# A change to a kernel

A Trainium2 kernel in raw Bass for eight cores. Each change is traced through the code before it is run; then its result is given, and at the end why.

## The inputs

From the reference program:

~~~python
kernel_name = 'mk_seq_preln_d1_jaxref_1024_a7b6de'
def setup_inputs(seed: int = 0):
    np.random.seed(seed)
    _w = jnp.asarray
    def _L0_attn_setup():
        import jax, jax.numpy as jnp
        import numpy as np
        D_MODEL = 1024
        NUM_HEADS = 16
        D_K = D_MODEL // NUM_HEADS
        THETA = 10000.0
        def _rope(x, positions):
            d = x.shape[-1]
            inv_freq = THETA ** (-jnp.arange(0, d, 2, dtype=jnp.float32) / d)
            ang = positions[:, :, None].astype(jnp.float32) * inv_freq[None, None, :]
            cos = jnp.cos(ang)[:, None, :, :]
            sin = jnp.sin(ang)[:, None, :, :]
            x1 = x[..., 0::2]
            x2 = x[..., 1::2]
            r1 = x1 * cos - x2 * sin
            r2 = x1 * sin + x2 * cos
            out = jnp.stack([r1, r2], axis=-1).reshape(x.shape)
            return out
        key = jax.random.key(seed)
        k1, k2, k3 = jax.random.split(key, 3)
        B, S = (4, 2048)
        x = jax.random.normal(k1, (B, S, D_MODEL), dtype=jnp.float32)
        W_qkv = jax.random.normal(k2, (3 * D_MODEL, D_MODEL), dtype=jnp.float32) * (1.0 / np.sqrt(D_MODEL))
        W_o = jax.random.normal(k3, (D_MODEL, D_MODEL), dtype=jnp.float32) * (1.0 / np.sqrt(D_MODEL))
        return {'x': x, 'W_qkv': W_qkv, 'W_o': W_o}
    _L0_attn_in = _L0_attn_setup()
    def _L0_ffn_setup():
        import jax, jax.numpy as jnp
        import numpy as np
        B, S, D, H, E = (64, 1024, 1024, 64, 8)
        EPS = 1e-05
        key = jax.random.key(seed)
        ks = jax.random.split(key, 8)
        x = jax.random.normal(ks[0], (B, S, D), jnp.float32)
        return {'x': x, 'ln_g': jnp.ones((D,), jnp.float32), 'ln_b': jnp.zeros((D,), jnp.float32), 'bn_g': jnp.ones((D,), jnp.float32), 'bn_b': jnp.zeros((D,), jnp.float32), 'bn_mean': jax.random.normal(ks[1], (D,), jnp.float32) * 0.01, 'bn_var': jnp.ones((D,), jnp.float32), 'Wr': jax.random.normal(ks[2], (D, E), jnp.float32) * 0.02, 'br': jnp.zeros((E,), jnp.float32), 'W_down': jax.random.normal(ks[3], (E, D, H), jnp.float32) * 0.02, 'b_down': jnp.zeros((E, H), jnp.float32), 'W_up': jax.random.normal(ks[4], (E, H, D), jnp.float32) * 0.02, 'b_up': jnp.zeros((E, D), jnp.float32)}
    _L0_ffn_in = _L0_ffn_setup()
    _d = {
        "L0_attn_x": _L0_attn_in["x"],
        "L0_attn_W_qkv": _L0_attn_in["W_qkv"],
        "L0_attn_W_o": _L0_attn_in["W_o"],
        "L0_ffn_ln_g": _L0_ffn_in["ln_g"],
        "L0_ffn_ln_b": _L0_ffn_in["ln_b"],
        "L0_ffn_bn_g": _L0_ffn_in["bn_g"],
        "L0_ffn_bn_b": _L0_ffn_in["bn_b"],
        "L0_ffn_bn_mean": _L0_ffn_in["bn_mean"],
        "L0_ffn_bn_var": _L0_ffn_in["bn_var"],
        "L0_ffn_Wr": _L0_ffn_in["Wr"],
        "L0_ffn_br": _L0_ffn_in["br"],
        "L0_ffn_W_down": _L0_ffn_in["W_down"],
        "L0_ffn_b_down": _L0_ffn_in["b_down"],
        "L0_ffn_W_up": _L0_ffn_in["W_up"],
        "L0_ffn_b_up": _L0_ffn_in["b_up"],
    }
    _x0 = _d["L0_attn_x"]
    _d["L0_attn_x"] = jax.random.normal(jax.random.fold_in(jax.random.key(seed), 1), (32, 2048, 1024), dtype=_x0.dtype)
    del _x0
    return _d
~~~

## The kernel

This version passes the check below. Parts that the changes do not touch are left out, as marked.

~~~python
import numpy as np
import concourse.bass as bass
import concourse.mybir as mybir
from concourse.bass_utils import run_bass_kernel_spmd
F32 = mybir.dt.float32
BF16 = mybir.dt.bfloat16
U32 = mybir.dt.uint32
AF = mybir.ActivationFunctionType
ALU = mybir.AluOpType
AX = mybir.AxisListType
D = 1024
NH = 16
DK = 64
NE = 8
HE = 64
THETA = 10000.0
EPS = 1e-5
CSHIFT = 24.0
NCORES = 8
DC = D // 128
NPAIR = NH // 2
VW = 192 * NPAIR
PERM64 = []
for _blk in range(2):
    PERM64 += [2 * (16 * _blk + j) for j in range(16)]
# ... lines 26 to 31 stand in the diff
    STEPS = [(p, qb, j) for p in range(NPAIR) for qb in range(NQB)
             for j in range(4 * qb + 4)]
    NS = len(STEPS)
    SPP = NS // NPAIR
# ... lines 36 to 45 stand in the diff
        return STEPS[i][2] == 4 * STEPS[i][1] + 3
    def group(s, i):
        return s * NG + STEPS[i][0] * NQB + STEPS[i][1]
    NDIAG = sum(diag(i) for i in range(NS))
    DIAG_AT = {i: k for k, i in enumerate(i for i in range(NS) if diag(i))}
    nc = bass.Bass("TRN2", target_bir_lowering=False)
    def dram_in(name, shape, dtype=F32):
        return nc.dram_tensor(name, shape, dtype, kind="ExternalInput").ap()
    x_hbm = dram_in("x", [BC, S, D])
    out_hbm = nc.dram_tensor("out", [BC, S, D], F32, kind="ExternalOutput").ap()
    wqk_d = dram_in("wqk", [NPAIR, 128, 2 * DC * 128])
# ... lines 57 to 60 left out
    ropeA_d = dram_in("ropeA", [128, S])
    ropeB_d = dram_in("ropeB", [128, S])
# ... lines 63 to 68 left out
    x1_d = nc.dram_tensor("x1_d", [S, D], F32).ap()
    top = [16640]
    def at(name, shape, dtype, offset):
        return nc.alloc_sbuf_tensor_at(name, shape, dtype, offset=offset)
    def sb(name, shape, dtype):
        size = int(np.prod(shape[1:])) * (2 if dtype == BF16 else 4)
        t = at(name, shape, dtype, top[0])
        top[0] += (size + 31) // 32 * 32
        return t
    uT_at = top[0]
    uT = sb("uT", [128, DC * S], BF16)
    aT = sb("aT", [128, DC * S], BF16)
    vsb_at = top[0]
# ... lines 82 to 87 stand in the diff
    u1b = [sb(f"u1b{i}", [128, D], BF16) for i in range(2)]
    zb_at = top[0]
    zb = [sb(f"zb{i}", [128, D], BF16) for i in range(2)]
    wupsel = at("wupsel", [128, D], BF16, u1b_at)
    hT = at("hT", [128, S], BF16, zb_at)
    xu = [at(f"xu{i}", [128, D], F32, uT_at + 4096 * i) for i in range(8)]
    xv = [at(f"xv{i}", [128, D], F32, vsb_at + 4096 * i) for i in range(8)]
    ident = sb("ident_s", [128, 128], BF16)
# ... lines 96 to 116 left out
    Dr = top[0]
    Er = Dr + 16384
    Fr = Er + 16384
    qk = [[at(f"qk{i}{'qk'[w]}", [128, S], BF16, Dr + 8192 * i + 4096 * w)
           for w in range(2)] for i in range(2)]
    wv = at("wvb", [128, DC * D], BF16, Dr)
    wqk = [at(f"wqkb{i}", [128, 2 * DC * 128], BF16, Er + 4096 * i) for i in range(2)]
    qks = [at(f"qks{i}", [128, 512], F32, Er + 8192 + 2048 * i) for i in range(2)]
# ... lines 125 to 131 stand in the diff
    t32 = [at(f"t32_{i}", [128, D], F32, Fr + 8192 + 4096 * i) for i in range(2)]
    acc = at("acc", [128, D], F32, Fr + 16384)
    wug = at("wug", [65, D + 4], F32, Fr + 8192)
    wdg = at("wdg", [128, DC * HE], F32, Fr + 8192 + 4608)
    assert Fr + 20480 <= nc.sbuf_usable_end, (Fr + 20480, nc.sbuf_usable_end)
    ps = nc.alloc_psum_tensor("ps", [128, 4096], F32)
    def bank(b, n=1):
        return ps[:, 512 * b:512 * (b + n)]
    def bank16(b):
        return bank(b).bitcast(BF16)
    def sem(name):
        return nc.alloc_semaphore(name)
    s_id, s_c, s_rp, s_cst, s_wo, s_gat = (
        sem(n) for n in ("ident_ld", "const_ld", "rope_ld", "const_ready", "wo_ld", "gather_ld"))
    s_wv = [sem(f"wv_ld{i}") for i in range(2)]
    s_wqk = [sem(f"wqk_ld{i}") for i in range(2)]
    s_xa = [sem(f"xa_ld{i}") for i in range(4)]
    s_xr = [sem(f"xr_ld{i}") for i in range(2)]
    s_xu = [sem(f"xu_ld{i}") for i in range(8)]
    s_xv = [sem(f"xv_ld{i}") for i in range(8)]
    s_sr = [sem(f"xr_st{i}") for i in range(2)]
    s_su = [sem(f"xu_st{i}") for i in range(8)]
    s_fin = sem("last_st")
# ... lines 155 to 162 stand in the diff
    s_rt, s_rtd, s_rta, s_rtp, s_sel, s_h, s_hev, s_y, s_yev = (
        sem(n) for n in ("route_pe", "route_dve", "route_act", "route_pool", "sel", "h_mm", "h_ev",
                         "y_mm", "y_add"))
    NCONST = 5
    RT_PE, RT_DVE = 4, 13
    def x_tile(s, t):
        if t < 8:
            return xu[t]
        if s == BC - 1:
            return xv[t - 8]
        return xu[t - 8] if t < 14 else xr[t - 14]
    def x_loaded(s, t):
        if t < 8:
            return s_xu[t], 16 * (2 * s + 1 if t < 6 else s + 1)
        if s == BC - 1:
            return s_xv[t - 8], 16
        return (s_xu[t - 8], 16 * (2 * s + 2)) if t < 14 else (s_xr[t - 14], 16 * (9 * s + 1))
    def x1_stored(s, t):
        if t < 8:
            return s_su[t], 16 * (2 * s + 1 if t < 6 else s + 1)
        return (s_su[t - 8], 16 * (2 * s + 2)) if t < 14 else (s_sr[t - 14], 16 * (9 * s + 1))
    def y_loaded(q, t):
# ... lines 185 to 199 stand in the diff
                ins = e.transpose(dst[:, c * 128:(c + 1) * 128],
                                  src[:, c * 128:(c + 1) * 128], ident[:, :])
            return ins
        def tr(n):
            e.wait_ge(s_u1, n + 1)
            if n >= 2:
                e.wait_ge(s_u1T, n - 1)
            transposes(bank16(6 + n % 2), u1b[n % 2]).then_inc(s_tr, 1)
        def vmm(n):
# ... lines 209 to 211 left out
            if n >= 2:
                e.wait_ge(s_vev, n - 1)
            if t < 2 and n >= NT:
                e.wait_ge(s_x1, n - 1)
            for c in range(DC):
                if t == 0 and c % 4 == 0:
                    e.wait_ge(s_wv[c // 4], 32 * (n // NT + 1))
                for nb in range(2):
                    ins = e.matmul(bank(o + nb),
                                   uT[:, c * S + t * 128:c * S + (t + 1) * 128],
                                   wv[:, c * D + nb * 512:c * D + (nb + 1) * 512],
                                   start=(c == 0), stop=(c == DC - 1),
                                   skip_group_check=True)
            ins.then_inc(s_vmm, 1)
        def qkmm(m, lo, hi, b):
            p, k = (m % NTIL) // TPP, m % TPP
            P = m // TPP
            qb, w = k // 2, k % 2
            for c in range(lo, hi):
                ins = e.matmul(bank(b),
                               wqk[P % 2][:, (w * DC + c) * 128:(w * DC + c + 1) * 128],
                               uT[:, c * S + qb * 512:c * S + qb * 512 + 512],
                               start=(c == 0), stop=(c == DC - 1))
            if hi == DC:
                ins.then_inc(s_qk, 1)
        def scores(s, i):
            p, qb, j = STEPS[i]
            I = s * NS + i
            sg = max(0, j - 4 * qb) * 128
            if I >= 2:
                e.wait_ge(s_exp, I - 1)
            e.wait_ge(s_rope, s * NTIL + p * TPP + 2 * qb + 2)
            for h in range(2):
                r = slice(64 * h, 64 * h + 64)
                ins = e.matmul(bank(2 * (I % 2) + h)[:, sg:512],
                               qk[p % 2][1][r, j * 128:(j + 1) * 128],
# ... lines 248 to 268 stand in the diff
            e.wait_ge(s_norm, s * NG + (NPAIR - 1) * NQB + t // 4 + 1)
            if t == 0:
                e.wait_ge(s_wo, 64 * (s + 1))
            if t >= 2:
                e.wait_ge(s_x1, n - 1)
            for c in range(DC):
                for nb in range(2):
                    ins = e.matmul(bank(o + nb),
                                   aT[:, c * S + t * 128:c * S + (t + 1) * 128],
                                   wo[:, c * D + nb * 512:c * D + (nb + 1) * 512],
                                   start=(c == 0), stop=(c == DC - 1),
                                   skip_group_check=True)
            ins.then_inc(s_womm, 1)
        def ztr(n):
# ... lines 283 to 285 left out
            if n % NT == 0:
                e.wait_ge(s_pvev, 2 * (n // NT + 1) * NG)
            transposes(bank16(4 + n % 2), zb[n % 2]).then_inc(s_ztr, 1)
        def route_sum(q):
# ... lines 290 to 292 left out
            for c in range(DC):
                ins = e.matmul(bank(4)[:, c:c + 1], acc[:, c * 128:(c + 1) * 128],
                               ones[:, 0:1], start=True, stop=True, skip_group_check=True)
            ins.then_inc(s_rt, 1)
        def route_logits(q):
            e.wait_ge(s_rtd, RT_DVE * q + 2)
            for c in range(DC):
                ins = e.matmul(bank(5)[0:1, 0:NE], zbn[:, c:c + 1],
                               wr[:, c * NE:(c + 1) * NE],
                               start=(c == 0), stop=(c == DC - 1))
            ins.then_inc(s_rt, 1)
        def route_spread(q):
            e.wait_ge(s_rtd, RT_DVE * q + 8)
            e.matmul(bank(4)[:, 0:2], ones[0:1, :], rows[0:1, 32:34],
                     start=True, stop=True).then_inc(s_rt, 1)
        def route_bias(q):
            e.wait_ge(s_gat, 32 * (q + 1))
            for c in range(DC):
                ins = e.matmul(bank(5)[0:HE, 0:1], wdg[:, c * HE:(c + 1) * HE],
                               cols[:, DC + c:DC + c + 1],
                               start=(c == 0), stop=(c == DC - 1))
            ins.then_inc(s_rt, 1)
        def hmm(q, tb):
            g = q * NQB + tb
            if tb == 0:
                e.wait_ge(s_rtd, RT_DVE * (q + 1))
            if tb >= 2:
                e.wait_ge(s_hev, g - 1)
            for c in range(DC):
                ins = e.matmul(bank(4 + tb % 2)[0:HE, :], wdsel[:, c * HE:(c + 1) * HE],
                               aT[:, c * S + tb * 512:c * S + tb * 512 + 512],
                               start=(c == 0), stop=(c == DC - 1))
            ins.then_inc(s_h, 1)
        def ymm(q, x, b):
            t, nb = x // 2, x % 2
            if x == 0:
                e.wait_ge(s_hev, (q + 1) * NQB)
                e.wait_ge(s_sel, 2 * (q + 1))
            e.matmul(bank(b), hT[0:97, t * 128:(t + 1) * 128],
                     wupsel[0:97, nb * 512:(nb + 1) * 512],
                     start=True, stop=True).then_inc(s_y, 1)
        e.wait_ge(s_id, 16)
        tr(0)
        for s in range(BC):
            q = s - 1
            for t in range(NT):
# ... lines 339 to 342 left out
                if q >= 0:
# ... lines 344 to 353 left out
                    if t == 9:
                        for tb in range(NQB):
                            hmm(q, tb)
            e.wait_ge(s_wqk[(s * NPAIR) % 2], 16 * ((s * NPAIR) // 2 + 1))
            e.wait_ge(s_u1T, (s + 1) * NT)
            for k in range(TPP):
                m = s * NTIL + k
# ... lines 361 to 394 stand in the diff
                    ztr(s * NT + t - 3)
                if s + 1 < BC and t == NT - 2:
                    tr((s + 1) * NT)
        q = BC - 1
        for t in range(13, NT):
            ztr(q * NT + t)
        route_sum(q)
# ... lines 402 to 404 left out
        for tb in range(NQB):
            hmm(q, tb)
        for x in range(2 * NT):
            if x >= 4:
                e.wait_ge(s_yev, 32 * q + x - 3)
            ymm(q, x, 4 + x % 4)
    def scalar_program(e):
# ... lines 412 to 419 left out
        def vev(n):
            t = n % NT
            e.wait_ge(s_vmm, n + 1)
            dst = (vsb[:, t * VW:(t + 1) * VW].rearrange("p (g b c) -> p g b c", b=3, c=64)
                   [:, :, 0:3:2, :])
            src = bank(2 * (n % 2), 2).rearrange("p (g b c) -> p g b c", b=2, c=64)
            e.copy(dst, src).then_inc(s_vev, 1)
# ... lines 427 to 438 left out
        def zev(n):
            t = n % NT
            e.wait_ge(s_ztr, n + 1)
            dst = (aT[:, :].rearrange("p (c q) -> p c q", q=S)
# ... lines 443 to 449 left out
        def hev(q, tb):
            g = q * NQB + tb
# ... lines 452 to 454 left out
            e.activation(hT[0:HE, tb * 512:(tb + 1) * 512], bank(4 + tb % 2)[0:HE, :],
                         AF.Relu, bias=bdsel[:, 0:1]).then_inc(s_hev, 1)
# ... lines 457 to 464 left out
        for s in range(BC):
            q = s - 1
            for t in range(NT):
# ... lines 468 to 476 left out
                    zev(q * NT + 13 + t)
                if q >= 0 and t == 9:
                    for tb in range(NQB):
                        hev(q, tb)
            for i in range(NS):
                p, qb, j = STEPS[i]
                I = s * NS + i
# ... lines 484 to 490 stand in the diff
                        e.wait_ge(s_sel, 2 * s)
                src = bank(2 * (I % 2), 2).rearrange("p (h f) -> p h f", h=2)[:, :, sg:512]
                dst = PT[I % NPT][:, :].rearrange("p (h f) -> p h f", h=2)[:, :, sg:512]
                e.activation(dst, src, AF.Exp, bias=-CSHIFT, scale=0.125).then_inc(s_exp, 1)
            for t in range(NT):
                n = s * NT + t
                if t >= 3:
# ... lines 498 to 501 left out
                if s + 1 < BC and t >= NT - 4 and t < NT - 1:
                    rstd1((s + 1) * NT + t - (NT - 4))
        q = BC - 1
# ... lines 505 to 508 left out
        for tb in range(NQB):
            hev(q, tb)
    def vector_program(e):
# ... lines 512 to 523 left out
        def evac1(n):
            t, s1 = n % NT, n // NT
            e.wait_ge(s_tr, n + 1)
            if t == 0 and s1 > 0:
                e.wait_ge(s_t, n - 2)
                for i in range(8):
                    e.wait_ge(s_su[i], 16 * (2 * s1 if i < 6 else s1))
            dst = (uT[:, :].rearrange("p (c q) -> p c q", q=S)
                   [:, :, t * 128:(t + 1) * 128])
            src = bank16(6 + n % 2).rearrange("p (c f) -> p c f", f=128)
            e.tensor_copy(dst, src).then_inc(s_u1T, 1)
# ... lines 535 to 563 stand in the diff
                        ).then_inc(s_rb, 1)
        def x1add(s, t):
            n = s * NT + t
            x = x_tile(s, t)
            e.wait_ge(s_womm, n + 1)
            e.wait_ge(*x_loaded(s, t))
            e.tensor_add(x[:, :], bank(2 * (n % 2), 2), x[:, :]).then_inc(s_x1, 1)
        def stats2(s, t):
# ... lines 572 to 575 left out
            e.bn_stats(st6b[n % 2][:, 6:12], x[:, 512:1024]).then_inc(s_bn2, 1)
            e.wait_ge(s_bn2, n + 1)
            e.bn_aggr(mv2[n % 2][:, :], st6b[n % 2][:, :]).then_inc(s_st2, 1)
        def norm2(s, t):
            n = s * NT + t
            e.wait_ge(s_rs2, n + 1)
            if n >= 2:
                e.wait_ge(s_zb, n - 1)
# ... lines 584 to 590 stand in the diff
            b = RT_DVE * q
            e.wait_ge(s_rt, RT_PE * q + 1)
            e.scalar_tensor_tensor(zbn[:, :], bank(4)[:, 0:DC], 1.0 / S, gA[:, :],
                                   ALU.mult, ALU.mult).then_inc(s_rtd, 1)
            e.wait_ge(s_rtd, b + 1)
            e.tensor_add(zbn[:, :], zbn[:, :], gB[:, :]).then_inc(s_rtd, 1)
        def route_softmax(q):
            b = RT_DVE * q
            e.wait_ge(s_rt, RT_PE * q + 2)
            e.tensor_add(rows[0:1, 0:8], bank(5)[0:1, 0:NE], br[:, :]).then_inc(s_rtd, 1)
# ... lines 601 to 614 left out
        def route_rows(q):
            b = RT_DVE * q
            e.wait_ge(s_rt, RT_PE * q + 3)
            e.tensor_copy(gi[:, :], bank(4)[:, 0:2]).then_inc(s_rtd, 1)
# ... lines 619 to 623 left out
        def select_down(q):
# ... lines 625 to 631 left out
            e.tensor_add(bdsel[:, :], bank(5)[0:HE, 0:1],
                         wug[0:HE, D:D + 1]).then_inc(s_rtd, 1)
        def select_up(q):
            e.wait_ge(s_rtp, 2 * (q + 1))
            e.wait_ge(s_rtd, RT_DVE * q + 12)
            e.tensor_copy(wupsel[0:65, :], wug[0:65, 0:D]).then_inc(s_sel, 1)
            e.wait_ge(s_sel, 2 * q + 1)
            e.tensor_sub(wupsel[96:97, :], wug[64:65, 0:D], wupsel[64:65, :]
                         ).then_inc(s_sel, 1)
# ... lines 641 to 647 stand in the diff
            else:
                to = x_tile(q, t)
            e.tensor_add(to[:, h], bank(b), to[:, h]).then_inc(s_yev, 1)
        e.memset(epsc[:, 0:1], EPS)
        e.memset(epsc[:, 1:2], EPS * EPS).then_inc(s_cst, 1)
        e.memset(vsb[:, :].rearrange("p (t b c) -> p t b c", b=3, c=64)[:, :, 1:2, :],
                 1.0).then_inc(s_cst, 1)
# ... lines 655 to 670 left out
        for s in range(BC):
# ... lines 672 to 687 left out
                    if t == 7:
                        route_rows(q)
                    if t == 8:
                        select_down(q)
            if s == 0:
                e.wait_ge(s_rp, 32)
            for k in range(TPP):
# ... lines 695 to 714 stand in the diff
                    evac1(n1)
                x1add(s, t)
                stats2(s, t)
                if t >= 1:
                    norm2(s, t - 1)
                if s + 1 < BC:
                    if t == NT - 4:
# ... lines 722 to 729 left out
        q = BC - 1
# ... lines 731 to 736 left out
        for x in range(2 * NT):
            yadd(q, x, 4 + x % 4)
    def gpsimd_program(e):
        def load_wqk(P):
            e.dma_start(out=wqk[P % 2][:, :], in_=wqk_d[P % NPAIR]).then_inc(s_wqk[P % 2], 16)
# ... lines 742 to 745 left out
        def load_wv(c):
            e.dma_start(out=wv[:, c * 2048:(c + 1) * 2048],
                        in_=wv_d[:, c * 2048:(c + 1) * 2048]).then_inc(s_wv[c // 2], 16)
        def rope_mul(m):
            qb = (m % TPP) // 2
            e.wait_ge(s_qkev, m + 1)
            e.tensor_mul(qks[m % 2][:, :], qks[m % 2][:, :],
                         ropeB[:, qb * 512:qb * 512 + 512]).then_inc(s_rmul, 1)
        def rope_add(m):
            p, k = (m % NTIL) // TPP, m % TPP
            qb, w = k // 2, k % 2
            e.wait_ge(s_rmul, m + 1)
            e.tensor_add(qk[p % 2][w][:, qb * 512:qb * 512 + 512],
                         t1b[m % 2][:, :], qks[m % 2][:, :]).then_inc(s_rope, 1)
        def mask(s, i):
            p, qb, j = STEPS[i]
            I = s * NS + i
            sg = (j - 4 * qb) * 128
            e.wait_ge(s_exp, I + 1)
            blk = PT[I % NPT][:, :].rearrange("p (h f) -> p h f", h=2)[:, :, sg:sg + 128]
            e.affine_select(blk, blk, pattern=[[0, 2], [1, 128]], compare_op=ALU.is_ge,
                            fill=0.0, base=0, channel_multiplier=-1).then_inc(s_msk, 1)
        def normalise(G):
            p, qb = (G % NG) // NQB, G % NQB
            e.wait_ge(s_rb, G + 1)
            e.tensor_mul(aT[:, p * S + qb * 512:p * S + qb * 512 + 512],
                         nrm[G % 2][:, :], rb[G % 2][:, :]).then_inc(s_norm, 1)
# ... lines 773 to 790 left out
        def clear_hidden(q):
            e.wait_ge(s_acc, (q + 1) * NT)
            e.wait_ge(s_ztr, (q + 1) * NT)
            e.memset(hT[64:128, :], 1.0).then_inc(s_rtp, 1)
        def clear_up(q):
            if q + 1 < BC:
                e.wait_ge(s_tr, (q + 1) * NT + 15)
            e.memset(wupsel[64:128, :], 0.0).then_inc(s_rtp, 1)
            e.wait_ge(s_rtp, 2 * (q + 1))
        for c in range(4):
            load_wv(c)
        load_wqk(0)
        load_wqk(1)
        for s in range(BC):
            q = s - 1
            if q >= 0:
                e.wait_ge(s_womm, s * NT)
                load_wqk(s * NPAIR)
                load_wqk(s * NPAIR + 1)
                clear_hidden(q)
                gather(q)
                clear_up(q)
            else:
                e.wait_ge(s_rp, 32)
# ... lines 815 to 841 stand in the diff
                    e.wait_ge(s_s, (s + 1) * NS)
                    load_wv(2)
                if s + 1 < BC and t == 5:
                    load_wv(3)
        q = BC - 1
        clear_hidden(q)
        gather(q)
        clear_up(q)
    def sync_program(e):
# ... lines 851 to 856 stand in the diff
        def load_x(s, t):
# ... lines 858 to 864 stand in the diff
            elif s > 0:
                e.wait_ge(*y_stored(s - 1, t))
            e.dma_start(out=x_tile(s, t)[:, :], in_=x_hbm[s, t * 128:(t + 1) * 128, :]
                        ).then_inc(x_loaded(s, t)[0], 16)
        def store_x1(s, t):
            e.wait_ge(s_x1, s * NT + t + 1)
            e.dma_start(out=x1_d[t * 128:(t + 1) * 128, :], in_=x_tile(s, t)[:, :]
# ... lines 872 to 881 left out
        def store_y(q, t):
            e.wait_ge(s_yev, 2 * q * NT + 2 * t + 2)
            e.dma_start(out=out_hbm[q, t * 128:(t + 1) * 128, :], in_=xr[t % 2][:, :]
                        ).then_inc(s_sr[t % 2], 16)
        def store_last(t):
            e.wait_ge(s_yev, 2 * (BC - 1) * NT + 2 * t + 2)
            e.dma_start(out=out_hbm[BC - 1, t * 128:(t + 1) * 128, :],
                        in_=x_tile(BC - 1, t)[:, :]).then_inc(s_fin, 16)
# ... lines 890 to 895 left out
        for s in range(BC):
# ... lines 897 to 913 left out
            if s + 1 < BC:
# ... lines 915 to 919 left out
            if s + 1 < BC:
# ... lines 921 to 929 left out
        for i in range(2):
            e.wait_ge(s_sr[i], 16 * 9 * (BC - 1))
# ... lines 932 to 938 left out
def _host_weights(W_qkv, W_o, ln_g, ln_b, bn_g, bn_b, bn_mean, bn_var,
                  Wr, br, W_down, b_down, W_up, b_up, S):
    import ml_dtypes
    d = {}
    wqk = np.empty((NPAIR, 128, 2, DC, 128), np.float32)
    for p in range(NPAIR):
        for w in range(2):
            rows = np.concatenate([W_qkv[w * D + (2 * p) * 64 + PERM64],
                                   W_qkv[w * D + (2 * p + 1) * 64 + PERM64]], axis=0)
            wqk[p, :, w] = rows.reshape(128, DC, 128).transpose(2, 1, 0)
    d["wqk"] = wqk.reshape(NPAIR, 128, 2 * DC * 128)
# ... lines 950 to 960 left out
    pos = np.arange(S, dtype=np.float64)
    inv = THETA ** (-np.arange(0, DK, 2, dtype=np.float64) / DK)
    A64 = np.empty((64, S), np.float64)
    B64 = np.empty((64, S), np.float64)
    for blk in range(2):
        pair = np.arange(16 * blk, 16 * blk + 16)
        ang = pos[None, :] * inv[pair][:, None]
# ... lines 968 to 983 left out
def kernel(L0_attn_x, L0_attn_W_qkv, L0_attn_W_o, L0_ffn_ln_g, L0_ffn_ln_b,
# ... lines 985 to 987 left out
    Bfull, S, _ = L0_attn_x.shape
    B_core = Bfull // NCORES
    nc = build_program(B_core, S)
    shared = _host_weights(
        L0_attn_W_qkv, L0_attn_W_o, L0_ffn_ln_g, L0_ffn_ln_b, L0_ffn_bn_g,
        L0_ffn_bn_b, L0_ffn_bn_mean, L0_ffn_bn_var, L0_ffn_Wr, L0_ffn_br,
        L0_ffn_W_down, L0_ffn_b_down, L0_ffn_W_up, L0_ffn_b_up, S)
# ... lines 995 to 999 left out
~~~

## The check

Each version is built for the chip and then run in the instruction-level simulator with its race detector on. The run must end, and the outputs must be finite and agree with the reference within bounds. A version can fail by a data race, a semaphore race, a deadlock, NaN or inf, wrong values, a read of memory that it has not written, or a refusal by the build. The simulator fills memory that was never written with NaN and refuses most reads of bytes that still belong to an earlier tile.

## Change 1, to the kernel above

~~~diff
--- before.py
+++ after.py
@@ -26,6 +26,117 @@
     PERM64 += [2 * (16 * _blk + j) + 1 for j in range(16)]
 PERM64 = np.array(PERM64)
 SHUF16 = list(range(16, 32)) + list(range(16))
+def plan_attention(steps, npair, nqb, npt):
+    SLOT, EXP0, LATE, MASK = 512, 240, 900, 3300
+    COPY, REST, QKEV, YEV = 3230, 7200, 6700, 3300
+    MAXP, PVMAX, RDY, HOLD, SPAN = 4, 3, 100, 2, 234
+    LAGMAX, FORCE, AHEAD = 5, 3, 0
+    ns = len(steps)
+    def width(i):
+        return 512 - 128 * max(0, steps[i][2] - 4 * steps[i][1])
+    def diag(i):
+        return steps[i][2] >= 4 * steps[i][1]
+    def last(i):
+        return steps[i][2] == 4 * steps[i][1] + 3
+    items = []
+    for n, r in enumerate(range(nqb, npair * nqb)):
+        items.append(("P", r))
+        if n % 2 == 1:
+            items.append(("Y", n // 2))
+    items += [("Y", y) for y in range((npair - 1) * nqb // 2, 16)]
+    slots = {"P": 16, "Y": 2}
+    total = sum(slots[k] for k, _ in items)
+    work = [0]
+    for i in range(ns):
+        work.append(work[-1] + EXP0 + 4 * width(i))
+    pe = act = dve = free = ready = 0
+    exp_end, usable, read = {}, {}, {}
+    nxt = cur = pos = did = it = 0
+    prev, rest = [], None
+    firsts, proj, ends, border, rests = [], [], {}, {}, {}
+    while nxt < ns or prev or cur < len(items) or rest is not None:
+        until = 1e15
+        if it < ns:
+            if it >= 2:
+                pe = max(pe, exp_end[it - 2] + 200)
+            pe += width(it)
+            begin = max(act, pe + LATE)
+            if it >= npt:
+                begin = max(begin, read[it - npt] + LATE)
+            act = begin + EXP0 + 4 * width(it)
+            exp_end[it] = act
+            usable[it] = act + (MASK if diag(it) else 200)
+            until = act - width(min(it + 1, ns - 1)) - LATE
+        burst = ended = None
+        near = (HOLD and nxt < ns and not any(last(x) for x in prev)
+                and any(last(x) for x in range(nxt, min(nxt + HOLD, ns))))
+        if cur < len(items) and pe >= ready - RDY:
+            n = slots[items[cur][0]]
+            behind = int(work[min(it + 1, ns)] * total / (SPAN * 2370.0)) + 1 - did
+            lim = n // 2 if pos < n // 2 else n
+            if near and it < ns and lim == n:
+                lim -= 1
+            tail = sum(width(x) for x in prev)
+            k = 0
+            while pos + k < lim and k < MAXP and (
+                    it >= ns or behind > k
+                    or (pe + SLOT * (k + 1) + tail <= until and behind - k > -AHEAD)):
+                k += 1
+            if k:
+                burst = (cur, pos, pos + k)
+                pe += SLOT * k
+                did += k
+                pos += k
+                if pos == n:
+                    ended = (items[cur][0], pe)
+                    ends[it] = cur
+                    cur += 1
+                    pos = 0
+        done = None
+        for k in prev:
+            pe += width(k)
+            read[k] = pe
+            if last(k):
+                done = (k, pe)
+        rests[it] = []
+        if done:
+            if rest is not None:
+                dve += REST
+                rests[it].append((rest[0], True))
+            dve = max(dve, done[1] + LATE) + COPY
+            free = dve + 300
+            border[it] = done[0]
+            rest = (done[0], it)
+        if ended:
+            dve = max(dve, ended[1] + LATE) + (QKEV if ended[0] == "P" else YEV)
+            ready = dve + 300
+        elif rest is not None and rest[1] < it:
+            left = 99
+            if cur < len(items):
+                left = slots[items[cur][0]] - pos
+            if left >= 7 or it - rest[1] >= 6 or it >= ns or pe < ready:
+                dve = max(dve, pe) + REST
+                rests[it].append((rest[0], False))
+                rest = None
+        now = []
+        while nxt < ns and nxt < it and len(now) < PVMAX:
+            j = steps[nxt][2]
+            if (now and last(now[-1])) or (j == 0 and nxt and nxt - 1 not in read):
+                break
+            ok = max(usable[nxt], free if j == 0 else 0)
+            if it - nxt < npt - FORCE:
+                if ok > pe + RDY:
+                    break
+                if it - nxt < LAGMAX and it < ns and pe + 2 * width(nxt) > until:
+                    break
+            pe = max(pe, ok) + width(nxt)
+            now.append(nxt)
+            nxt += 1
+        firsts.append(now)
+        proj.append(burst)
+        prev = now
+        it += 1
+    return items, firsts, proj, ends, border, rests
 def build_program(BC, S):
     NT = S // 128
     NQB = S // 512
@@ -36,10 +147,21 @@
     NG = NPAIR * NQB
     TPP = 2 * NQB
     NTIL = NPAIR * TPP
-    LAG = 4
-    NPT = 6
-    FILL = (3, 3, 2, 0, 0)
-    assert SPP >= 5 * TPP and NT == 16
+    NPT = 8
+    assert NT == 16 and NQB == 4
+    ITEMS, FIRSTS, PROJ, ENDS, BORDER, RESTS = plan_attention(STEPS, NPAIR, NQB, NPT)
+    NIT = len(FIRSTS)
+    PHASE = {}
+    for _f in FIRSTS:
+        if _f:
+            _o = (max(PHASE.values(), default=-1) + 1)
+            PHASE.update({_i: _o for _i in _f})
+    FLIP = {i: o % 2 for i, o in PHASE.items()}
+    NPROJ = [sum(k == "P" for k, _ in ITEMS[:n]) for n in range(len(ITEMS) + 1)]
+    NUP = [n - m for n, m in enumerate(NPROJ)]
+    ENDED_AT = {ITEMS[c]: it for it, c in ENDS.items()}
+    LAST_P = ENDED_AT[("P", NPAIR * NQB - 1)]
+    REST_AT = {i: it for it, v in RESTS.items() for i, _ in v}
     def diag(i):
         return STEPS[i][2] >= 4 * STEPS[i][1]
     def last(i):
@@ -82,6 +204,7 @@
     vsb = sb("vsb", [128, NT * VW], BF16)
     ropeA = sb("ropeA_s", [128, S], F32)
     ropeB = sb("ropeB_s", [128, S], F32)
+    xa_at = top[0]
     xa = [sb(f"xa{i}", [128, D], F32) for i in range(2)]
     xr = [sb(f"xr{i}", [128, D], F32) for i in range(2)]
     u1b_at = top[0]
@@ -125,7 +248,9 @@
     t1b = [at(f"t1b{i}", [128, 512], F32, Er + 12288 + 2048 * i) for i in range(2)]
     wo = at("wob", [128, DC * D], BF16, Er)
     wdsel = at("wdsel", [128, DC * HE], BF16, Er + 8192)
-    PT = [at(f"PT{i}", [128, 1024], BF16, Fr + 2048 * i) for i in range(NPT)]
+    PT = [at(f"PT{i}", [128, 1024], BF16, Fr + 2048 * i) for i in range(6)]
+    PT += [at(f"PT{6 + i}", [128, 1024], BF16, xa_at + 2048 * i) for i in range(2)]
+    pvy = at("pvy", [128, 512], F32, xa_at + 4096)
     nrm = [at(f"nrm{i}", [128, 512], F32, Fr + 12288 + 2048 * i) for i in range(2)]
     rb = [at(f"rb{i}", [128, 512], F32, Fr + 16384 + 2048 * i) for i in range(2)]
     xa += [at(f"xa{2 + i}", [128, D], F32, Fr + 4096 * i) for i in range(2)]
@@ -155,8 +280,9 @@
     s_bn, s_st1, s_ln1, s_rs1, s_u1, s_tr, s_u1T, s_vmm, s_vev = (
         sem(n) for n in ("bn_a", "stats1", "ln1", "rstd1", "u1", "tr", "u1T", "vmm", "vev"))
     s_qk, s_qkev, s_rmul, s_rope = (sem(n) for n in ("qk_mm", "qk_ev", "rope_mul", "rope"))
-    s_s, s_exp, s_msk, s_pva, s_pvb, s_pvev, s_rc, s_rb, s_norm = (
-        sem(n) for n in ("s_mm", "exp", "mask", "pv_mmA", "pv_mmB", "pv_ev", "l_rcp", "l_rb", "norm"))
+    s_s, s_exp, s_msk, s_pvf, s_pv, s_pvev, s_sum, s_rc, s_rb, s_norm, s_half = (
+        sem(n) for n in ("s_mm", "exp", "mask", "pv_first", "pv_second", "pv_ev", "l_sum", "l_rcp",
+                         "l_rb", "norm", "proj_half"))
     s_womm, s_x1, s_bn2, s_st2, s_ln2, s_rs2, s_t, s_zb, s_acc, s_ztr, s_zT = (
         sem(n) for n in ("wo_mm", "x1", "bn_b", "stats2", "ln2", "rstd2", "t32", "zb", "acc",
                          "ztr", "zT"))
@@ -185,15 +311,6 @@
         return s_xr[t % 2], 16 * (9 * q + 2 + t // 2)
     def y_stored(q, t):
         return s_sr[t % 2], 16 * (9 * q + 2 + t // 2)
-    def y_at(i):
-        p, l = i // SPP, i % SPP
-        if p < NPAIR - 1 and l % 10 == 9:
-            return 4 * p + l // 10
-        if p == NPAIR - 1 and l % 5 == 4 and l < 20:
-            return 4 * p + l // 5
-        return None
-    def job(i):
-        return i // 5 if 0 <= i < 5 * TPP * (NPAIR - 1) else None
     def tensor_program(e):
         def transposes(dst, src):
             for c in range(DC):
@@ -248,21 +365,84 @@
                                qk[p % 2][0][r, qb * 512 + sg:qb * 512 + 512],
                                start=True, stop=True)
             ins.then_inc(s_s, 1)
-        def pv(s, i, h, s_done):
+        def pv_first(s, i):
             p, qb, j = STEPS[i]
             I = s * NS + i
             sg = max(0, j - 4 * qb) * 128
-            x = 2 * group(s, i) + h
             e.wait_ge(s_exp, I + 1)
             if diag(i):
                 e.wait_ge(s_msk, s * NDIAG + DIAG_AT[i] + 1)
-            if j == 0 and x >= 3:
-                e.wait_ge(s_pvev, x - 2)
-            e.matmul(bank(4 + x % 3)[:, sg:512],
-                     vsb[:, j * VW + p * 192 + 64 * h:j * VW + p * 192 + 64 * h + 128],
-                     PT[I % NPT][:, 512 * h + sg:512 * h + 512],
-                     start=(j == 0), stop=last(i),
-                     skip_group_check=True).then_inc(s_done, 1)
+            if j == 0 and I > 0:
+                e.wait_ge(s_pvev, 2 * group(s, i))
+            for k in range(2):
+                h = k ^ FLIP[i]
+                r = slice(64 * k, 64 * k + 64)
+                e.matmul(bank(4 + h)[:, sg:512],
+                         vsb[r, j * VW + p * 192 + 64 * h:j * VW + p * 192 + 64 * h + 128],
+                         PT[I % NPT][r, 512 * h + sg:512 * h + 512],
+                         start=(j == 0), stop=False,
+                         skip_group_check=True).then_inc(s_pvf, 1)
+        def pv_second(s, i, ready):
+            p, qb, j = STEPS[i]
+            I = s * NS + i
+            sg = max(0, j - 4 * qb) * 128
+            e.wait_ge(s_pvf, 2 * (s * NS + ready + 1))
+            for k in range(2):
+                h = k ^ FLIP[i] ^ 1
+                r = slice(64 * k, 64 * k + 64)
+                e.matmul(bank(4 + h)[:, sg:512],
+                         vsb[r, j * VW + p * 192 + 64 * h:j * VW + p * 192 + 64 * h + 128],
+                         PT[I % NPT][r, 512 * h + sg:512 * h + 512],
+                         start=False, stop=last(i),
+                         skip_group_check=True).then_inc(s_pv, 1)
+        def banks_free(s, n):
+            e.wait_ge(s_qkev, s * NTIL + TPP + 2 * NPROJ[n])
+            if s > 0:
+                e.wait_ge(s_yev, 32 * (s - 1) + 2 * NUP[n])
+        def halves_done(s, n):
+            q = max(0, s)
+            up = NUP[n] + (q - 1) * NUP[-1] if s > 0 else 0
+            e.wait_ge(s_half, 2 * (s * NPROJ[-1] + NPROJ[n] + up + 1))
+        def proj_rows(s, n, r, lo, hi):
+            p, qb = r // NQB, r % NQB
+            P = s * NPAIR + p
+            if lo == 0:
+                if qb == 0:
+                    e.wait_ge(s_wqk[P % 2], 16 * (P // 2 + 1))
+                banks_free(s, n)
+            if lo == DC:
+                halves_done(s, n)
+            for x in range(lo, hi):
+                c, second = x % DC, x // DC
+                for k in range(2):
+                    w = k ^ second
+                    rr = slice(64 * k, 64 * k + 64)
+                    ins = e.matmul(bank(6 + w),
+                                   wqk[P % 2][rr, (w * DC + c) * 128:(w * DC + c + 1) * 128],
+                                   uT[rr, c * S + qb * 512:c * S + qb * 512 + 512],
+                                   start=(x == 0), stop=(x == 2 * DC - 1),
+                                   skip_group_check=True)
+                    if x == DC - 1:
+                        ins.then_inc(s_half, 1)
+                    if x == 2 * DC - 1:
+                        ins.then_inc(s_qk, 1)
+        def up_rows(s, n, t, lo, hi):
+            q = s - 1
+            for x in range(lo, hi):
+                if x == 0:
+                    banks_free(s, n)
+                    if t == 0:
+                        e.wait_ge(s_hev, (q + 1) * NQB)
+                        e.wait_ge(s_sel, 2 * (q + 1))
+                else:
+                    halves_done(s, n)
+                for k in range(2):
+                    nb = k ^ x
+                    rr = slice(64 * k, 64 * k + 64)
+                    e.matmul(bank(6 + nb), hT[rr, t * 128:(t + 1) * 128],
+                             wupsel[rr, nb * 512:(nb + 1) * 512],
+                             start=(x == 0), stop=(x == 1),
+                             skip_group_check=True).then_inc(s_half if x == 0 else s_y, 1)
         def womm(s, t):
             n = s * NT + t
             o = 2 * (n % 2)
@@ -361,34 +541,23 @@
                 if k >= 2:
                     e.wait_ge(s_qkev, m - 1)
                 qkmm(m, 0, DC, 7 - k % 2)
-            for i in range(NS + LAG + 1):
-                if i < NS:
-                    if i == 0:
-                        e.wait_ge(s_vev, (s + 1) * NT)
-                    scores(s, i)
-                if LAG <= i < NS + LAG:
-                    pv(s, i - LAG, 0, s_pva)
-                if i > LAG:
-                    pv(s, i - LAG - 1, 1, s_pvb)
-                J = job(i)
-                if J is not None:
-                    m = s * NTIL + TPP + J
-                    if J % TPP == 0 and i % 5 == 0:
-                        P = m // TPP
-                        e.wait_ge(s_wqk[P % 2], 16 * (P // 2 + 1))
-                    if i % 5 == 0:
-                        e.wait_ge(s_qkev, m)
-                        if q >= 0 and J >= 2:
-                            e.wait_ge(s_yev, 32 * q + J // 2)
-                    lo = sum(FILL[:i % 5])
-                    if FILL[i % 5]:
-                        qkmm(m, lo, lo + FILL[i % 5], 7)
-                x = y_at(i)
-                if q >= 0 and x is not None:
-                    e.wait_ge(s_qkev, s * NTIL + TPP + min(i // 5 + 1, NTIL - TPP))
-                    if x > 0:
-                        e.wait_ge(s_yev, 32 * q + x)
-                    ymm(q, x, 7)
+            for it in range(NIT):
+                if it == 0:
+                    e.wait_ge(s_vev, (s + 1) * NT)
+                if it < NS:
+                    scores(s, it)
+                if PROJ[it] is not None:
+                    n, lo, hi = PROJ[it]
+                    kind, r = ITEMS[n]
+                    if kind == "P":
+                        proj_rows(s, n, r, lo, hi)
+                    elif q >= 0:
+                        up_rows(s, n, r, lo, hi)
+                if it > 0:
+                    for i in FIRSTS[it - 1]:
+                        pv_second(s, i, FIRSTS[it - 1][-1])
+                for i in FIRSTS[it]:
+                    pv_first(s, i)
             for t in range(NT):
                 womm(s, t)
                 if t >= 3:
@@ -484,7 +653,7 @@
                 sg = max(0, j - 4 * qb) * 128
                 e.wait_ge(s_s, I + 1)
                 if I >= NPT:
-                    e.wait_ge(s_pvb, I - NPT + 1)
+                    e.wait_ge(s_pv, 2 * (I - NPT + 1))
                 if i == 0:
                     e.wait_ge(s_u1, (s + 1) * NT)
                     if s > 0:
@@ -535,29 +704,31 @@
         def qkev(m, b):
             k = m % TPP
             qb = k // 2
-            e.wait_ge(s_qk, m + 1)
+            e.wait_ge(s_qk, m + 1 if m % NTIL < TPP else m // 2 * 2 + 2)
             if m >= 2:
                 e.wait_ge(s_rope, m - 1)
             e.stream_shuffle(qks[m % 2][:, :], bank(b), SHUF16)
             e.tensor_mul(t1b[m % 2][:, :], bank(b),
                          ropeA[:, qb * 512:qb * 512 + 512]).then_inc(s_qkev, 1)
-        def pvev(s, i, h, s_done):
+        def pv_copy(s, i):
             I, G = s * NS + i, group(s, i)
-            x = 2 * G + h
-            e.wait_ge(s_done, I + 1)
-            if h == 0 and G >= 2:
+            e.wait_ge(s_pv, 2 * (I + 1))
+            if G >= 2:
                 e.wait_ge(s_norm, G - 1)
-            if h == 0 and s > 0 and i == 3:
+            if s > 0 and i == 3:
                 e.wait_ge(s_sel, 2 * s)
-            r, l = slice(64 * h, 64 * h + 64), slice(64 - 64 * h, 128 - 64 * h)
-            e.tensor_copy(nrm[G % 2][r, :], bank(4 + x % 3)[r, :])
-            e.transpose(rb[G % 2][l, :], bank(4 + x % 3)[l, :]).then_inc(s_pvev, 1)
+            e.tensor_copy(nrm[G % 2][:, :], bank(4)).then_inc(s_pvev, 1)
+            e.wait_ge(s_rb, G)
+            e.tensor_copy(pvy[:, :], bank(5)).then_inc(s_pvev, 1)
         def sums(G):
             e.wait_ge(s_pvev, 2 * G + 2)
+            e.transpose(rb[G % 2][64:128, :], nrm[G % 2][64:128, :])
+            e.transpose(rb[G % 2][0:64, :], pvy[0:64, :]).then_inc(s_sum, 1)
+            e.wait_ge(s_sum, G + 1)
             col = rb[G % 2][:, :].rearrange("p (b f) -> p b f", f=32)[:, :, 0:1]
             e.reciprocal(rcp[0:64, :].unsqueeze(2), col[64:128])
             e.reciprocal(rcp[64:128, :].unsqueeze(2), col[0:64]).then_inc(s_rc, 1)
-        def spread(G):
+            e.tensor_copy(nrm[G % 2][64:128, :], pvy[64:128, :])
             e.wait_ge(s_rc, G + 1)
             e.transpose(rb[G % 2][:, :].rearrange("p (b f) -> p b f", f=32),
                         rcp[:, :].unsqueeze(2).to_broadcast([128, 16, 32])
@@ -584,7 +755,7 @@
                 e.wait_ge(s_acc, n - 1)
             if t == 0:
                 e.wait_ge(s_norm, (s + 1) * NG)
-                e.wait_ge(s_pvb, (s + 1) * NS)
+                e.wait_ge(s_pv, 2 * (s + 1) * NS)
             e.tensor_scalar(t32[n % 2][:, :], x_tile(s, t)[:, :], mv2[n % 2][:, 0:1],
                             rs2[n % 2][:, 0:1], ALU.subtract, ALU.mult).then_inc(s_t, 1)
         def route_mean(q):
@@ -641,7 +812,7 @@
         def yadd(q, x, b):
             t, nb = x // 2, x % 2
             h = slice(512 * nb, 512 * nb + 512)
-            e.wait_ge(s_y, 2 * q * NT + x + 1)
+            e.wait_ge(s_y, 2 * q * NT + 2 * t + 2)
             if q < BC - 1:
                 to = xr[t % 2]
                 e.wait_ge(*y_loaded(q, t))
@@ -695,20 +866,22 @@
                 qkev(s * NTIL + k, 7 - k % 2)
                 if q >= 0 and k == 5:
                     select_up(q)
-            for i in range(NS + LAG + 3):
-                if LAG <= i < NS + LAG and last(i - LAG):
-                    pvev(s, i - LAG, 0, s_pva)
-                if LAG + 1 <= i < NS + LAG + 1 and last(i - LAG - 1):
-                    pvev(s, i - LAG - 1, 1, s_pvb)
-                J = job(i)
-                if J is not None and i % 5 == 2:
-                    qkev(s * NTIL + TPP + J, 7)
-                if i < NS and y_at(i) is not None and q >= 0:
-                    yadd(q, y_at(i), 7)
-                if LAG + 1 <= i < NS + LAG + 1 and last(i - LAG - 1):
-                    sums(group(s, i - LAG - 1))
-                if LAG + 2 <= i < NS + LAG + 2 and last(i - LAG - 2):
-                    spread(group(s, i - LAG - 2))
+            for it in range(NIT):
+                for i, early in RESTS[it]:
+                    if early:
+                        sums(group(s, i))
+                if it in BORDER:
+                    pv_copy(s, BORDER[it])
+                if it in ENDS:
+                    kind, r = ITEMS[ENDS[it]]
+                    for w in range(2):
+                        if kind == "P":
+                            qkev(s * NTIL + 2 * r + w, 6 + w)
+                        elif q >= 0:
+                            yadd(q, 2 * r + w, 6 + w)
+                for i, early in RESTS[it]:
+                    if not early:
+                        sums(group(s, i))
             for t in range(NT):
                 n1 = (s + 1) * NT
                 if s + 1 < BC and t == NT - 1:
@@ -815,27 +988,32 @@
             for k in range(TPP):
                 rope_mul(s * NTIL + k)
                 rope_add(s * NTIL + k)
-            for i in range(NS + LAG + 4):
-                p, l = i // SPP, i % SPP
-                if 2 <= i < NS + 2 and diag(i - 2):
-                    mask(s, i - 2)
-                if l == 1 and p < NPAIR - 2:
-                    e.wait_ge(s_qk, s * NTIL + (p + 1) * TPP)
-                    load_wqk(s * NPAIR + p + 2)
-                if i == NS - SPP + 6:
+            for it in range(NIT + 10):
+                if 2 <= it < NS + 2 and diag(it - 2):
+                    mask(s, it - 2)
+                for p in range(NPAIR - 2):
+                    if it == (1 if p == 0 else ENDED_AT[("P", p * NQB + NQB - 1)] + 2):
+                        e.wait_ge(s_qk, s * NTIL + (p + 1) * TPP)
+                        load_wqk(s * NPAIR + p + 2)
+                for k in range(4):
+                    n = ENDS[it - 3 - k] if it - 3 - k in ENDS else None
+                    if n is not None and ITEMS[n][0] == "P":
+                        m = s * NTIL + 2 * ITEMS[n][1] + k // 2
+                        if k % 2 == 0:
+                            rope_mul(m)
+                        else:
+                            rope_add(m)
+                if it == LAST_P + 7:
                     e.wait_ge(s_qk, (s + 1) * NTIL)
                     e.wait_ge(s_rope, (s + 1) * NTIL)
                     load_wo()
-                    if s + 1 < BC:
-                        e.wait_ge(s_s, s * NS + NS - SPP)
-                        load_wv(0)
-                        load_wv(1)
-                if job(i - 4) is not None and i % 5 == 4:
-                    rope_mul(s * NTIL + TPP + job(i - 4))
-                if job(i - 5) is not None and i % 5 == 0:
-                    rope_add(s * NTIL + TPP + job(i - 5))
-                if LAG + 3 <= i < NS + LAG + 3 and last(i - LAG - 3):
-                    normalise(group(s, i - LAG - 3))
+                if it == max(LAST_P + 7, NS - SPP + 4) and s + 1 < BC:
+                    e.wait_ge(s_s, s * NS + NS - SPP)
+                    load_wv(0)
+                    load_wv(1)
+                for i, at_it in REST_AT.items():
+                    if at_it + 4 == it:
+                        normalise(group(s, i))
             for t in range(NT):
                 accumulate(s, t)
                 if s + 1 < BC and t == 1:
@@ -851,6 +1029,9 @@
         def load_xa(n):
             if n >= 4:
                 e.wait_ge(s_u1, n - 3)
+            if n >= NT and n % NT < 2:
+                e.wait_ge(s_pv, 2 * (n // NT) * NS)
+                e.wait_ge(s_rb, (n // NT) * NG)
             e.dma_start(out=xa[n % 4][:, :],
                         in_=x_hbm[n // NT, (n % NT) * 128:(n % NT + 1) * 128, :]
                         ).then_inc(s_xa[n % 4], 16)
@@ -858,7 +1039,7 @@
             if t < 8:
                 e.wait_ge(s_qk, (s + 1) * NTIL)
             elif s == BC - 1:
-                e.wait_ge(s_pvb, (s + 1) * NS)
+                e.wait_ge(s_pv, 2 * (s + 1) * NS)
             elif t < 14:
                 e.wait_ge(*x1_stored(s, t - 8))
                 e.wait_ge(s_t, s * NT + t - 7)
~~~

### Trace

1. Hunks in order.
- `plan_attention`: new Python planner giving ITEMS, FIRSTS, PROJ, ENDS, BORDER and RESTS.
- Constants: NPT 6→8; LAG, FILL and job removed; FLIP, NPROJ, NUP, ENDED_AT and REST_AT added.
- SBUF: PT6 and PT7 at `xa_at` (xa[0]); pvy at `xa_at + 4096` (xa[1]).
- Semaphores: s_pva/s_pvb become s_pvf/s_pv; s_sum and s_half are new.
- PE: pv, projection and up-projection are split into 64-row halves; banks 4/5 for pv, 6/7 for the others.
- ScalarE: exp's slot wait uses s_pv.
- DVE: qkev wait, pv_copy, sums, norm2 wait, yadd wait, loop.
- Pool: loop rebuilt.
- Sync: load_xa and load_x waits.

2. Row tiles in pv. The Trainium skill's PSUM page says two different row tiles must not write one bank × quadrant at once. With FLIP=0, firsts send rows 0-63 to bank 4 and rows 64-127 to bank 5; seconds swap. Before seconds, `e.wait_ge(s_pvf, 2 * (s * NS + ready + 1))` covers every first of the phase, since `ready` is its last step. The next phase has FLIP=1: its firsts send tile 0 to bank 5, exactly where the previous seconds sent tile 0. PHASE counts only nonempty FIRSTS, so an empty iteration does not break the alternation. Across samples the parity may repeat, but a j==0 step waits `s_pvev >= 2*group`, so both banks are drained first. No collision.

3. Accumulation in pv. `start=(j == 0)` occurs once per bank, in pv_first, with sg=0 and so all 512 columns. The break on `last(now[-1])` keeps a phase inside one group. Each head receives both key halves, h = k^FLIP and k^FLIP^1. The sum is complete.

4. Projection. Slots 0-7 send tile 0 to bank 6 and tile 1 to bank 7; slots 8-15 swap. Does a burst cross slot 8? `lim = n // 2 if pos < n // 2 else n` prevents it, so `lo == DC` always meets halves_done. Counts: 28 P and 16 Y items. For s=1, n=0 the wait is 2*(28+0+0+1)=58; sample 0 gave 56, since its Y items are skipped, and this item gives two. For s=2 it is 2*(56+16+1), also exact.
banks_free at n=0 waits 8 qkev, the whole prologue; a later n adds 2*NPROJ[n] and 2*NUP[n]. qkev waits `m // 2 * 2 + 2`, needed because s_qk's first increment of a pair belongs to w=1; it does so.

5. up_rows widens the contraction from 97 to 128 rows. Are rows 97-127 written? `e.memset(hT[64:128, :], 1.0)` and `e.memset(wupsel[64:128, :], 0.0)` cover them, so they add zero. The row-65..95 terms are zero as before. yadd waits 2t+2, both halves. In the final drain yadd(4) needs ymm 5, which waits s_yev 32q+2, that is yadd 0 and 1: no cycle.

6. pv_copy and sums. Bank 4 holds V0 in rows 0-63 and sums in 64-127; bank 5 the reverse, from the 192-wide vsb layout. The sums go through nrm[64:128] and pvy[0:64]; then V1 overwrites nrm[64:128]. The transpose that reads it finished at `e.wait_ge(s_sum, G + 1)`. pvy is reused only after `e.wait_ge(s_rb, G)`; the DVE loop emits the early sums(G-1) before pv_copy(G), so this does not block. nrm's reuse waits s_norm for G-2. The normaliser waits s_rb, raised by a later DVE instruction than the nrm copy.

7. Aliases on xa. PT6's first write, at step 6, follows exp step 0's `s_u1 >= (s+1)*NT`, so this sample's xa is consumed. The next sample's load of xa[0] or xa[1] waits all s_pv (2*NS per sample) and s_rb (NG), so PT6/7 and pvy are dead. Later loads into those two wait s_u1. Could the new wait stall sync ahead of a store that attention needs? The call sites are left out, so this stays open.

8. Planner against slot waits. exp(I) needs seconds of I-8. A first is forced once `it - nxt` reaches 5; a group border costs one iteration. Step i is thus in firsts by about i+6 and in seconds by i+7, before it=i+8. A missing entry would also raise at `read[it - npt]`. PE at `it` waits exp(it-2), whose slot was released by matmuls already issued.

9. Projection timing. Work per pair is 17408*4+40*240=79232, which allows 480*79232/554580≈68.6 slots, against 4*16+2*2=68 per pair. Pair 7's last P finishes near step 277; its row 3 is first needed at step 304. Does a projection overwrite qk too early? At the end of pair 5 at most int(411.4)+1=412 slots are done, and 408 precede pair 7, so no pair-7 tile is complete. Besides, rope_add follows s_qkev and s_qk, raised by PE after those scores, and the skill says matmuls complete in program order.

10. Pool cycles. mask(it-2) comes first in its iteration; the earlier items there depend on PE iterations at least one older. A P item takes at least four iterations, and the previous item's last rope_add comes at end+6, behind mask(end+4), whose scores PE has issued by end+4. Thus qkev at end+4 or later is reached. normalise(G-2) for a two-group-old border runs at rest+4, behind mask(rest+2). The shortest tight case, the border of qb=1, is eight steps after qb=0's, at least three iterations; the scores are issued. load_wo at LAST_P+7 follows the last rope_add at LAST_P+6. The range NIT+10 includes all trailing work.

11. Banks 6/7 after the loop. tr((s+1)*NT) writes bank 6, formerly a pv bank, now last read by yadd or qkev. PE's womm waits `s_x1`, raised by x1add, which DVE executes after those reads. Banks 4/5 at the next sample: pv_first waits exp, which ScalarE issues after hev and zev. Closed.

12. Remaining reuse. xv over vsb waits `s_pv` 2*(s+1)*NS. load_wv(0) and load_wv(1) overwrite qk[0] only after pair 6's scores. load_wqk(p+2) waits s_qk through pair p, so the shared buffer is free, and proj_rows waits s_wqk at qb==0.

13. No fault was met. The riskiest new access is two row tiles alternating on one bank, closed by the s_pvf and s_half waits together with FLIP. The residue is sync order in left-out lines. The forecast is a pass.

Verdict before the run: it passes the check (chance of passing: 82 in 100).

### Result

The version passed the check. It also gave the right result on a Trainium2 chip.

## Why change 1 passed

A near version failed with a data race:

~~~text
RaceCondition: Single-core race (core 0)
WRITE(pvy_128) without proper synchronization with prior op READ(pvy_128) which is DVE instruction #115, but this WRITE is only synchronized with DVE instructions through #114.
Prior Instruction I-27789 : DVE TensorCopy out=[dt.float32@nrm0_129_set+32768:[[512, 64], [1, 512]]] in=[dt.float32@pvy_128_set+32768:[[512, 64], [1, 512]]] 
Current Instruction I-27794 : DVE TensorCopy out=[dt.float32@pvy_128_set:[[512, 128], [1, 512]]] in=[dt.float32@ps_set+2560:[[4096, 128], [1, 512]]]  update:S[pv_ev]++1
~~~

From that version to this one:

~~~diff
--- before.py
+++ after.py
@@ -719,4 +719,5 @@
                 e.wait_ge(s_sel, 2 * s)
             e.tensor_copy(nrm[G % 2][:, :], bank(4)).then_inc(s_pvev, 1)
+            e.wait_ge(s_rb, G)
             e.tensor_copy(pvy[:, :], bank(5)).then_inc(s_pvev, 1)
         def sums(G):
~~~

The easiest place to break is the single buffer `pvy`, which each group refills. `sums(G)` reads it twice. The transpose of `pvy[0:64, :]` is closed by `e.wait_ge(s_sum, G + 1)`. The copy `e.tensor_copy(nrm[G % 2][64:128, :], pvy[64:128, :])` raises no semaphore, and the following `e.wait_ge(s_rc, G + 1)` covers only the reciprocals before it. The transpose after the copy raises `s_rb`, so in the next group's `pv_copy`, `e.wait_ge(s_rb, G)` waits past `sums(G-1)`, copy included, before bank 5 is written into `pvy`.

The near version lacked that wait. Its message matches: I-27789 reads `pvy` at offset 32768 = 64 × 512, partitions 64 to 127, into `nrm0`. I-27794 writes all of `pvy` from `ps` at 2560 = 5 × 512, bank 5, with `pv_ev`. The order it still had reaches #114, likely the second reciprocal, one short of the copy at #115. `s_norm` at G-1 covers only group G-2.

The rule comes from the message: program order on DVE alone does not count as synchronization. The Trainium skill's page "VectorE: DVE Perf Modes" says that the drain after a DVE instruction does not make a same-engine read-after-write safe; the hazard here is a write after a read, and no run of the near version on a chip is shown. The kernel before the change had no `pvy`.

The trace in hindsight. Step 6 decided the near version's point: it named `pvy` and closed it with `e.wait_ge(s_rb, G)`, the very line the near version lacked. Steps 2 to 4 closed the row-tile, accumulation and `s_half` risks; their counts recompute (28 P and 16 Y items, waits of 58 and 146). In step 9, 79232, 554580, 68.6, 412 and 408 recompute too. Step 7 left the sync call sites open because they are left out; the clean run shows no deadlock there. Step 8's "about i+6" and step 9's "near step 277" are estimates from the planner's formula, not a traced schedule.

To carry over. When a change adds a single-buffered staging tile read by several instructions on one engine, find the semaphore raised by its last reader or by a later compute instruction of that engine (a nop after it does not serve), and check that the next writer, even on the same engine, waits for that one or a later one and not only for an earlier one, or, on the same engine, that an explicit drain stands between.
